# A change to a kernel

A Trainium2 kernel in raw Bass. Each change is traced through the code before it is run; then its result is given, and at the end why.

## The inputs

From the reference program:

~~~python
kernel_name = 'mk_decoder_preln_d1_seqx_r8_5bb291'
~~~

The reference program's inputs, by name, type and shape:

~~~text
x: float32 [8, 256, 128]
ctx_1024: float32 [8, 256, 128]
L0_attn_norm_w: float32 [128]
L0_attn_Wq: float32 [128, 1024]
L0_attn_Wkv: float32 [128, 2048]
L0_attn_Wout: float32 [1024, 128]
L0_attn_Wg: float32 [128, 16]
L0_ffn_Wg: float32 [128, 12]
L0_ffn_Wup: float32 [12, 128, 512]
L0_ffn_bup: float32 [12, 512]
L0_ffn_Wdown: float32 [12, 512, 128]
L0_ffn_bdown: float32 [12, 128]
~~~

## The kernel

This version passes the check below. Parts that the changes do not touch are left out, as marked.

~~~python
from contextlib import ExitStack
import numpy as np
import concourse.bass as bass
from concourse import mybir
F32 = mybir.dt.float32
F32R = mybir.dt.float32r
BF16 = mybir.dt.bfloat16
I32 = mybir.dt.int32
ALU = mybir.AluOpType
ACT = mybir.ActivationFunctionType
AX = mybir.AxisListType
P = 128
B, S, D = 8, 256, 128
T = S // P
NT = B * T
H, DH = 16, 64
PAIRS = H // 2
BLOCKS = 3
RH, RD = 16, 8
HALF = RH * RD * RD // 2
E, HID, TOPK = 12, 512, 3
HC = HID // P
N = B * S
SLOTS = 256
HALVES = SLOTS // P
UNITS = (N * TOPK + E * (P - 1)) // P
EARLY = -(-((B - 2) * S * TOPK - E * (SLOTS - 1)) // SLOTS)
SMALL = E - 1
LATE = -(-(UNITS - HALVES * EARLY - SMALL) // HALVES)
BIG = EARLY + LATE
TILES = BIG + SMALL
DEPTH = 6
CAP = N + SLOTS
PAD = S + SLOTS
ROWS = E * CAP + SLOTS
ROW = D + 2
SKIP = 1 << 20
FOUT = 4
SCALE = DH ** -0.5
NEG = -3.0e38
FOUND = 3.0e38
LN_EPS = 1e-5
RMS_EPS = float(np.finfo(np.float32).eps)
MAGIC = float(0x5F3759DF)
MAX8 = 8
LGW = E + MAX8
def retention_tables():
    half = RD // 2
    base = (np.arange(0, RD, 2, dtype=np.float32) + np.float32(0.4 * RD)) / np.float32(1.4 * RD)
# ... lines 50 to 55 left out
    sign = np.tile([-1.0, 1.0], half)
# ... lines 57 to 61 left out
    return np.stack(out).reshape(4, T, P, D).transpose(2, 0, 1, 3).astype(np.float32).copy()
def bc(ap, dim, n):
    shape = list(ap.shape)
    return ap.unsqueeze(dim).broadcast_to(shape[:dim] + [n] + shape[dim:])
def decoder(nc, x, ctx, norm_w, wq, wkv, wout, wg, f_wg, f_wup, f_bup, f_wdown, f_bdown, tables, out):
    with ExitStack() as stack:
        def sb(name, shape, dt=F32):
            return stack.enter_context(nc.sbuf_tensor(name, shape, dt))
        def bank(name):
            return stack.enter_context(nc.psum_tensor(name, [P, 512], F32))
        def sem(name):
            return stack.enter_context(nc.semaphore(name))
        x_all = sb("x_all", [P, NT, D])
        wq_sb = sb("wq_sb", [P, H * DH])
        wkv_sb = sb("wkv_sb", [P, 2 * H * DH])
# ... lines 77 to 109 left out
        p_sb = sb("p_sb", [P, 2, 2, BLOCKS * P])
        pT = sb("pT", [P, 2, 2, (BLOCKS + 1) * P])
# ... lines 112 to 116 left out
        x2b = sb("x2b", [P, T, D])
# ... lines 118 to 125 left out
        ctx_b = sb("ctx_b", [P, T, D])
# ... lines 127 to 157 left out
        result_row = sb("result_row", [P, T, TOPK], I32)
        packed = sb("packed", [P, T, TOPK, ROW])
        padding = sb("padding", [P, PAD // P, ROW])
# ... lines 161 to 182 left out
        base = sb("base", [P, E + 1])
# ... lines 184 to 190 left out
        row_i = sb("row_i", [P, DEPTH, HALVES], I32)
        weight = sb("weight", [P, DEPTH, HALVES])
        bdn_sb = sb("bdn_sb", [P, E, D])
        with ExitStack() as first:
            def early(name, shape):
                return first.enter_context(nc.sbuf_tensor(name, shape, F32R))
            kv_hi, kv_lo = early("kv_hi", [P, T, 2, HALF]), early("kv_lo", [P, T, 2, HALF])
            wv_hi, wv_lo = early("wv_hi", [P, H * DH]), early("wv_lo", [P, H * DH])
            wqk_hi, wqk_lo = early("wqk_hi", [P, 2, H * DH]), early("wqk_lo", [P, 2, H * DH])
        hT = sb("hT", [P, 2, HC, SLOTS])
        y_in = sb("y_in", [P, TOPK * FOUT * D])
        y_sb = sb("y_sb", [P, DEPTH, HALVES, D])
        wup_hi = sb("wup_hi", [P, 2, HID], F32R)
        wup_lo = sb("wup_lo", [P, 2, HID], F32R)
        xgT_hi = sb("xgT_hi", [P, 2, SLOTS], F32R)
        xgT_lo = sb("xgT_lo", [P, 2, SLOTS], F32R)
        xg = sb("xg", [P, DEPTH, HALVES, ROW])
        sb("rest_of_early", [P, 512])
        y3 = [a[:, 0:TOPK * FOUT * D].rearrange("p (k n d) -> p k n d", k=TOPK, n=FOUT) for a in (
            wkv_sb, y_in,
            p_sb[:, :, :, :].rearrange("p a h k -> p (a h k)"), pT[:, :, :, :].rearrange("p a h k -> p (a h k)"))]
        kv_last = wkv_sb[:, :].rearrange("p (t a n) -> p t a n", t=T, a=2)
        spare = sb("spare", [P, 1])
        spare_p = sb("spare_p", [P, 3 + T * TOPK])
        sc = stack.enter_context(nc.psum_tensor("sc", [P, 3, 512], F32))
        zb = bank("zb")
        tb = [bank("tb_a"), bank("tb_b")]
# ... lines 218 to 221 left out
        def halves(n):
            return HALVES if n < BIG else 1
        def results_before(n):
            return 16 * sum(halves(m) for m in range(n % DEPTH, n, DEPTH))
        def wup_one(n):
            return v_sb[:, n % 2, 0:HID // DH, :].rearrange("p h d -> p (h d)")
        def xgT_one(n):
            return v_sb[:, n % 2, HID // DH:HID // DH + P // DH, :].rearrange("p h d -> p (h d)")
        def place_of(n):
            if n < EARLY:
                return first_plan, n
            return (plan, n - EARLY) if n < BIG else (small_plan, n - BIG)
        def state_bank(b, half):
            return ob if b == B - 1 and half else xb
        def ffn_out(n):
            return ob if n > 1 and n % 2 == 0 else zb
        FIRST, OTHERS = slice(0, P), slice(P, H * DH)
        LAST_CHAIN = 3
        def score_bank(w, h):
            return 1 if h else 2 * w
        def score_place(w, h):
            return score_bank(w, h) - w
        ld_x, ld_xs, ld_wq, ld_wk, ld_wv, ld_wo, ld_n, ld_g, ld_tab, ld_bd, ld_ctx, ld_up, ld_dn, stored = (
            sem(n) for n in ("ld_x", "ld_xs", "ld_wq", "ld_wk", "ld_wv", "ld_wo", "ld_n", "ld_g", "ld_tab", "ld_bd", "ld_ctx", "ld_up", "ld_dn", "stored"))
        ld_e = [sem(f"ld_e{u}") for u in range(DEPTH)]
        scattered = [sem(f"scattered{u}") for u in range(DEPTH)]
        dispatched, padded, ld_y = sem("dispatched"), sem("padded"), [sem(f"ld_y{c}") for c in range(NT // FOUT)]
        consts = sem("consts")
        consts_v = sem("consts_v")
        tables_ready = sem("tables_ready")
        pe_bup, a_bup, a_wqk = sem("pe_bup"), sem("a_bup"), sem("a_wqk")
        stat1 = sem("stat1")
        pe_S, pe_T, pe_PV, pe_Z, pe_XT, pe_G, pe_V, pe_OUT, pe_RET, pe_XN, pe_LG = (
            sem(n) for n in ("pe_S", "pe_T", "pe_PV", "pe_Z", "pe_XT", "pe_G", "pe_V", "pe_OUT",
                             "pe_RET", "pe_XN", "pe_LG"))
        v_nm, v_split, v_xlo, v_rg, v_norm, v_V, v_x1, v_x2, v_xn2, v_ret, v_xc3, v_xn3, v_lg, v_dl, v_xrn, v_chain = (
            sem(n) for n in ("v_nm", "v_split", "v_xlo", "v_rg", "v_norm", "v_V", "v_x1", "v_x2", "v_xn2", "v_ret", "v_xc3", "v_xn3",
                             "v_lg", "v_dl", "v_xrn", "v_chain"))
        a_P, a_PA, a_qk, a_hi_wv, a_PT, a_V, a_xT, a_xN, a_ge, a_xn3T, a_el = (
            sem(n) for n in ("a_P", "a_PA", "a_qk", "a_hi_wv", "a_PT", "a_V", "a_xT", "a_xN", "a_ge", "a_xn3T", "a_el"))
        a_kv, v_kv = sem("a_kv"), sem("v_kv")
        p_kv, p_q, p_sum, p_ret, p_pack, p_keep, p_cell, p_chain = (
            sem(n) for n in ("p_kv", "p_q", "p_sum", "p_ret", "p_pack", "p_keep", "p_cell", "p_chain"))
        pe_CNT, v_hit, v_filled, v_slot, v_pad, v_first, v_plan, v_fin = (sem(n) for n in ("pe_CNT", "v_hit", "v_filled", "v_slot", "v_pad", "v_first", "v_plan", "v_fin"))
        f_row = sem("f_row")
        f_T, f_hi, f_w, f_xg, f_up, f_gelu, f_dn, f_y, f_out = (
            sem(n) for n in ("f_T", "f_hi", "f_w", "f_xg", "f_up", "f_gelu", "f_dn", "f_y", "f_out"))
        xs = nc.dram_tensor("tokens_by_expert", (ROWS, ROW), F32, kind="Internal").ap()
        ys = nc.dram_tensor("results_by_token", (TOPK * N, D), F32, kind="Internal").ap()
        def at(b, per, k):
            if isinstance(b, tuple):
                return b[0] * per + (b[1] * per + k)
            return b * per + k
        def wait(eng, s, value):
            if not isinstance(value, int) or value > 0:
                eng.wait_ge(s, value)
        def back(b):
            return (b[0], b[1] - 1) if isinstance(b, tuple) else b - 1
        def after(b):
            return (b[0], b[1] + 1) if isinstance(b, tuple) else b + 1
        def tile_of(b, t):
            return (b[0] * T + (b[1] * T + t)) if isinstance(b, tuple) else b * T + t
        def lagged(cur, prev, s, lag):
            b = cur if s >= lag else prev
            if b is None:
                return None
            return b, (s - lag) % PAIRS
        block = stack.enter_context(nc.Block())
        @block.sync
        def _(sp):
            x_v = x.rearrange("b (t p) d -> p (b t) d", p=P)
            sp.dma_start(x_all[:, 0:T, :], x_v[:, 0:T, :]).then_inc(ld_x, 16)
            sp.dma_start(wkv_sb[:, 0:H * DH], wkv[:, 0:H * DH]).then_inc(ld_wk, 16)
            sp.dma_start(wkv_sb[:, H * DH:], wkv[:, H * DH:]).then_inc(ld_wv, 16)
            sp.dma_start(x_all[:, T:NT, :], x_v[:, T:NT, :]).then_inc(ld_xs, 16)
            sp.dma_start(tab[:, :, :, :], tables).then_inc(ld_tab, 16)
            sp.dma_start(ctx_b[:, :, :], ctx[0].rearrange("(t p) d -> p t d", p=P)).then_inc(ld_ctx, 16)
            sp.dma_start(wout_sb[:, :, :], wout.rearrange("(c p) d -> p c d", p=P)).then_inc(ld_wo, 16)
            sp.dma_start(fwg_sb[:, :], f_wg).then_inc(ld_wo, 16)
            sp.dma_start(bup_rows[:, :], f_bup.rearrange("e (c p) -> (e c) p", p=P)).then_inc(ld_wo, 16)
            sp.dma_start(bdn_sb[:, :, :], f_bdown.rearrange("(a e) d -> a e d", a=1).broadcast_to([P, E, D])).then_inc(ld_bd, 16)
            sp.dma_start(wup_all[:, :, :], f_wup.rearrange("e d n -> d e n")).then_inc(ld_up, 16)
            for e in range(E):
                sp.dma_start(wdn_all[:, e, :, :], f_wdown[e].rearrange("(c p) d -> p c d", p=P)).then_inc(ld_dn, 16)
            ctx_v = ctx.rearrange("b (t p) d -> b p t d", p=P)
            with sp.Fori(0, B - 1) as i:
                sp.wait_ge(p_kv, at((i, 1), T, 0))
                sp.dma_start(ctx_b[:, :, :], ctx_v[bass.ds(i + 1, 1)].rearrange("a p t d -> p (a t) d")).then_inc(ld_ctx, 16)
            def load(n):
                u = n % DEPTH
                table, k = place_of(n)
                if n >= DEPTH:
                    sp.wait_ge(f_row, n - DEPTH + 1)
                if n - DEPTH >= BIG:
                    sp.wait_ge(f_T, n - DEPTH + 1)
                r = sp.value_load(table[0:1, 0, k:k + 1], min_val=0, max_val=E * CAP)
                if n == 0:
                    sp.wait_ge(pe_Z, B * PAIRS)
                    sp.wait_ge(dispatched, (1 + (B - 2) * T * TOPK) * 16)
                if n == EARLY:
                    sp.wait_ge(dispatched, (1 + B * T * TOPK) * 16)
                sp.dma_start(xg[:, u, 0:halves(n), :], xs[bass.ds(r, halves(n) * P), :].rearrange("(a p) w -> p a w", p=P)).then_inc(ld_e[u], 16)
            sp.wait_ge(v_first, 1)
            for n in range(DEPTH):
                load(n)
            sp.wait_ge(v_pad, 1)
            with sp.Fori(0, E) as i:
                r = sp.value_load(pad_row[0:1, bass.ds(i, 1)], min_val=0, max_val=E * CAP - PAD)
                sp.dma_start(xs[bass.ds(r, PAD), :].rearrange("(a p) w -> p a w", p=P), padding[:, :, :]).then_inc(padded, 16)
            for n in range(DEPTH, EARLY):
                load(n)
            sp.wait_ge(v_plan, 1)
            for n in range(EARLY, TILES):
                if n == BIG - 1:
                    sp.wait_ge(v_plan, 2)
                load(n)
            sp.wait_ge(v_plan, 3)
            reached = [sp.value_load(landed[0:1, u:u + 1], min_val=results_before(BIG + (u - BIG) % DEPTH),
                                     max_val=results_before(TILES + (u - TILES) % DEPTH)) for u in range(DEPTH)]
            for u in range(DEPTH):
                sp.wait_ge(scattered[u], reached[u])
            y_v = ys.rearrange("(k n p) d -> p k n d", k=TOPK, p=P)
            for c in range(NT // FOUT):
                for k in range(TOPK):
                    n = slice(c * FOUT, (c + 1) * FOUT)
                    sp.dma_start(y3[c][:, k, :, :], y_v[:, k, n, :]).then_inc(ld_y[c], 16)
            out_v = out.rearrange("b (t p) d -> p (b t) d", p=P)
            for c in range(NT // FOUT):
                n = slice(c * FOUT, (c + 1) * FOUT)
                sp.wait_ge(f_out, c + 1)
                sp.dma_start(out_v[:, n, :], x_all[:, n, :]).then_inc(stored, 16)
            sp.wait_ge(stored, 16 * (NT // FOUT))
            for u in range(DEPTH):
                sp.wait_ge(scattered[u], results_before(TILES + (u - TILES) % DEPTH))
        @block.gpsimd
        def _(pool):
            pool.memset(ident[:, :], 0.0).then_inc(p_chain, 1)
            pool.wait_ge(p_chain, 1)
            pool.affine_select(out=ident[:, :], in_=ident[:, :], compare_op=ALU.not_equal, fill=1.0, base=0,
                               pattern=[[-1, P]], channel_multiplier=1).then_inc(consts, 1)
            pool.memset(ident16[:, :], 0.0).then_inc(p_chain, 1)
            pool.memset(mask16[:, :, :], 0.0).then_inc(p_chain, 1)
            pool.memset(tri[:, :], 1.0).then_inc(p_chain, 1)
            pool.memset(tri16[:, :], 1.0).then_inc(p_chain, 1)
            pool.memset(upto[:, :, :], 1.0).then_inc(p_chain, 1)
            pool.wait_ge(p_chain, 6)
            pool.affine_select(out=ident16[:, :], in_=ident16[:, :], compare_op=ALU.not_equal, fill=1.0, base=0,
                               pattern=[[-1, P]], channel_multiplier=1).then_inc(consts, 1)
            pool.affine_select(out=mask16[:, :, :], in_=mask16[:, :, :], compare_op=ALU.is_ge, fill=NEG, base=0,
                               pattern=[[0, 2], [-1, P]], channel_multiplier=1).then_inc(consts, 1)
            for m in (tri, tri16):
                pool.affine_select(out=m[:, :], in_=m[:, :], compare_op=ALU.is_ge, fill=0.0, base=0,
                                   pattern=[[1, P]], channel_multiplier=-1).then_inc(consts, 1)
            exact = dict(allow_small_or_imprecise_dtypes=True)
            pool.iota(region[:, :], [[CAP, E]], base=0, channel_multiplier=0, **exact).then_inc(tables_ready, 1)
            pool.iota(steps256[:, :], [[SLOTS, N // SLOTS]], base=0, channel_multiplier=0, **exact).then_inc(tables_ready, 1)
            pool.iota(steps128[:, :], [[P, N // P]], base=0, channel_multiplier=0, **exact).then_inc(tables_ready, 1)
            pool.iota(tau[:, :], [[1, LATE]], base=0, channel_multiplier=0, **exact).then_inc(tables_ready, 1)
            pool.iota(result_row[:, :, :], [[P, T], [N, TOPK]], base=0, channel_multiplier=1).then_inc(tables_ready, 1)
            pool.memset(padding[:, :, 0:D], 0.0)
            pool.memset(padding[:, :, D + 1:ROW], 0.0).then_inc(tables_ready, 1)
            pool.iota(padding[:, :, D:D + 1].bitcast(I32), [[0, PAD // P], [0, 1]], base=SKIP, channel_multiplier=0).then_inc(tables_ready, 1)
            pool.affine_select(out=upto[:, :, :], in_=upto[:, :, :], compare_op=ALU.is_ge, fill=0.0, base=0,
                               pattern=[[1, E], [-1, E]], channel_multiplier=0).then_inc(tables_ready, 1)
            pool.wait_ge(tables_ready, 7)
            pool.dma_start(xs[E * CAP:ROWS, :].rearrange("(a p) w -> p a w", p=P), padding[:, 0:SLOTS // P, :]).then_inc(dispatched, 16)
            pool.memset(spare_p[:, :], 0.0).then_inc(p_cell, 1)
            pool.wait_ge(ld_tab, 16)
            pool.wait_ge(v_split, 5)
            LINKS = 3 + 1 + 3
            BASE = 6
            def rotate(b, link0, src, dst, which):
                c, s = tab[:, 2 * which], tab[:, 2 * which + 1]
                def pairs(a):
                    return a.rearrange("p t (n two) -> p t n two", two=2)
                pool.tensor_tensor(kq1[:, :, :], src[:, :, :], c, ALU.mult).then_inc(p_chain, 1)
                for a, o in ((0, 1), (1, 0)):
                    pool.tensor_tensor(pairs(kq2[:, :, :])[:, :, :, a], pairs(src[:, :, :])[:, :, :, o],
                                       pairs(s)[:, :, :, a], ALU.mult).then_inc(p_chain, 1)
                pool.wait_ge(p_chain, at(b, LINKS, BASE + link0 + 3))
                return pool.tensor_tensor(dst[:, :, :], kq1[:, :, :], kq2[:, :, :], ALU.add)
            def keys(b, at_b, link0):
                pool.wait_ge(ld_ctx, at(b, 16, 16))
                rotate(at_b, link0, ctx_b, kt, 1).then_inc(p_chain, 1)
            def outer(b):
                wait(pool, pe_RET, at(b, 4, 0))
                keys(b, b, 0)
                pool.wait_ge(p_chain, at(b, LINKS, BASE + 4))
                for t in range(T):
                    products(t, kv).then_inc(p_kv, 1)
            def products(t, into):
                k = kt[:, t, :].rearrange("p (h d) -> p h d", h=RH)
                v = ctx_b[:, t, :].rearrange("p (h e) -> p h e", h=RH)
                o = into[:, t, :, :].rearrange("p a (h d e) -> p (a h) d e", d=RD, e=RD)
                return pool.tensor_tensor(o, bc(k, 3, RD), bc(v, 2, RD), ALU.mult)
            def retained(b, t):
                for half in range(2):
                    pool.wait_ge(v_ret, at(b, 4, 2 * t + half + 1))
                    n = 2 * (2 * t + half)
                    q4, q2 = sum4[:, :, :], sum2[:, :, :]
                    pr = prod[:, half, :].rearrange("p (n d) -> p n d", d=RD)
                    pool.tensor_tensor(q4, pr[:, :, 0:4], pr[:, :, 4:8], ALU.add).then_inc(p_sum, 1)
                    pool.wait_ge(p_sum, at(b, 8, n + 1))
                    pool.tensor_tensor(q2, q4[:, :, 0:2], q4[:, :, 2:4], ALU.add).then_inc(p_sum, 1)
                    pool.wait_ge(p_sum, at(b, 8, n + 2))
                    pool.tensor_tensor(ret[:, t, half * 64:(half + 1) * 64], q2[:, :, 0], q2[:, :, 1], ALU.add).then_inc(p_ret, 1)
            def queries(b, link0=4):
                if b == B - 2:
                    pool.wait_ge(p_chain, at(b, LINKS, BASE + link0))
                pool.wait_ge(v_xn2, at(b, 1, 1))
                rotate(b, link0, xn2, qt, 0).then_inc(p_q, 1)
            def carry(n):
                return pool.tensor_tensor(spare_p[:, n:n + 1], tri[:, 0:1], tri[:, 0:1], ALU.mult)
            def pack(b):
                pool.wait_ge(v_xn3, at(b, 1, 1))
                wait(pool, dispatched, at(b, 16 * T * TOPK, 16))
                carry(0)
                for t in range(T):
                    ins = pool.tensor_copy(packed[:, t, :, 0:D], bc(xn3[:, t, :], 1, TOPK))
                ins.then_inc(p_pack, 1)
            def send(b, n):
                t, k = divmod(n, TOPK)
                pool.indirect_dma_start(
                    out=xs, out_offset=bass.IndirectOffsetOnAxis(ap=slot_i[:, t, k:k + 1], axis=0),
                    in_=packed[:, t, k, :], in_offset=None).then_inc(dispatched, 16)
            def begin(b):
                if b == B - 1:
                    pool.wait_ge(padded, E * 16)
                pool.wait_ge(v_slot, at(b, 1, 1))
                pool.wait_ge(p_pack, at(b, 1, 1))
                carry(1)
            def dispatch(b):
                begin(b)
                for n in range(T * TOPK):
                    send(b, n)
            def keep(b):
                pool.wait_ge(v_x2, at(b, 1, 1))
                carry(2)
                pool.tensor_copy(x_all[:, bass.ds(tile_of(b, 0), T), :], x2b[:, :, :]).then_inc(p_keep, 1)
            def first_half(b, cur):
                begin(b)
                send(b, 0)
                pool.wait_ge(v_norm, at(cur, PAIRS, 1))
                carry(4)
                send(b, 1)
                pool.wait_ge(v_nm, at(cur, PAIRS, 4))
                carry(5)
                send(b, 2)
            def batch(b, older):
                queries(b)
                if older is not None:
                    send(older, 3)
                for t in range(T):
                    retained(b, t)
                    if older is not None:
                        send(older, 4 + t)
                keep(b)
                pack(b)
                outer(after(b))
                first_half(b, after(after(b)))
            outer(0)
            batch(0, None)
            with pool.Fori(0, B - 3) as i:
# ... lines 485 to 487 left out
            send(B - 3, 3)
            retained(B - 2, 0)
            send(B - 3, 4)
            retained(B - 2, 1)
            send(B - 3, 5)
            products(0, kv_last).then_inc(p_kv, 1)
            keep(B - 2)
            products(1, kv_last).then_inc(p_kv, 1)
            pack(B - 2)
            def scatter(n):
                u = n % DEPTH
                pool.wait_ge(p_cell, n + 1)
                pool.wait_ge(f_y, n + 1)
                carry(3).then_inc(p_cell, 1)
                for a in range(halves(n)):
                    pool.indirect_dma_start(
                        out=ys, out_offset=bass.IndirectOffsetOnAxis(ap=row_i[:, u, a:a + 1], axis=0),
                        in_=y_sb[:, u, a, :], in_offset=None,
                        bounds_check=TOPK * N - 1, oob_is_err=False).then_inc(scattered[u], 16)
            begin(B - 2)
            for n in range(3):
                send(B - 2, n)
            queries(B - 1)
            send(B - 2, 3)
            retained(B - 1, 0)
            scatter(0)
            send(B - 2, 4)
            keep(B - 1)
            send(B - 2, 5)
            scatter(1)
            pack(B - 1)
            dispatch(B - 1)
            for n in range(2, TILES):
                scatter(n)
        @block.scalar
        def _(act):
# ... lines 524 to 526 left out
            def high_q(c):
                act.activation(wqk_hi[:, 0, c], wq_sb[:, c], ACT.Copy, scale=SCALE).then_inc(a_wqk, 1)
            def high_k(c):
                act.activation(wqk_hi[:, 1, c], wkv_sb[:, c], ACT.Copy).then_inc(a_wqk, 1)
            def xT_out(b):
                act.wait_ge(pe_XT, at(b, 1, 1))
                act.activation(xN[:, :], zb[:, S:2 * S], ACT.Copy, scale=normw_sb[:, 0:1])
                act.activation(xN_hi[:, :], zb[:, S:2 * S], ACT.Copy, scale=normw_sb[:, 0:1]).then_inc(a_xN, 1)
            def next_x(b):
                act.wait_ge(v_xlo, at(b, 1, 1))
                if b != 0:
                    act.wait_ge(pe_Z, at(back(b), PAIRS, PAIRS))
                act.activation(xT_hi[:, :], xN_hi[:, :], ACT.Copy)
                act.activation(xT_lo[:, :], xN_lo[:, :], ACT.Copy).then_inc(a_xT, 1)
            def qk_out(b, s):
                act.wait_ge(pe_Z, at(b, PAIRS, s + 1))
                act.activation(qk[:, :, :].rearrange("p h j -> p (h j)"), zb[:, :], ACT.Copy).then_inc(a_qk, 1)
            def probs(b, s):
                act.wait_ge(v_nm, at(b, PAIRS, s + 1))
                w = s % 2
                for h in (1, 0):
                    k, n = score_bank(w, h), score_place(w, h)
                    act.activation(p_sb[:, w, h, 0:P], sc[:, k, S:S + P], ACT.Exp, bias=nmx[:, w, 0, n:n + 1],
                                   accum_out=total[:, w, 0, h:h + 1])
                    act.activation(p_sb[:, w, h, P:3 * P], sc[:, k, 0:S], ACT.Exp, bias=nmx[:, w, 1, n:n + 1],
                                   accum_out=total[:, w, 1, h:h + 1]).then_inc(a_PA if h else a_P, 1)
            def pT_out(b, s):
                act.wait_ge(pe_T, at(b, PAIRS, s + 1))
                wait(act, v_norm, at(b, PAIRS, s - 1))
                for h in range(2):
                    ins = act.activation(pT[:, s % 2, h, :], tb[h][:, :], ACT.Copy)
                ins.then_inc(a_PT, 1)
            def v_out(b, n, src, t, half):
                act.wait_ge(pe_V, at(b, 4, n))
                act.activation(v_sb[:, t, half * 8:half * 8 + 8, 0:DH], src[:, :].rearrange("p (h d) -> p h d", h=8), ACT.Copy).then_inc(a_V, 1)
            def kv_high(b, t):
                act.wait_ge(p_kv, at(b, T, t + 1))
                act.activation(kv_hi[:, t, :, :], kv[:, t, :, :], ACT.Copy).then_inc(a_kv, 1)
# ... lines 565 to 623 left out
            def gelu(n):
                for j in range(2):
                    act.wait_ge(f_up, 2 * n + j + 1)
                    w = halves(n) * P
                    for m in range(2):
                        c = 2 * j + m
                        ins = act.activation(hT[:, n % 2, c, 0:w], ffn_up[n % 2][j][:, m * w:(m + 1) * w],
                                             ACT.Gelu, bias=bup_sb[:, bass.ds(expert[n], 1), c:c + 1].rearrange("p a c -> p (a c)"))
                    ins.then_inc(f_gelu, 1)
# ... lines 633 to 644 left out
            def tokens_high(n):
                act.wait_ge(f_T, n + 1)
                to = xgT_hi[:, n % 2, :] if n < BIG else xgT_one(n)
                act.activation(to, ffn_T[:, 0:halves(n) * P], ACT.Copy).then_inc(f_hi, 1)
            def tile(n):
                if n + 1 < TILES:
                    up_high(n + 1)
                    tokens_high(n + 1)
                gelu(n)
# ... lines 654 to 667 left out
            def x_T(b):
                pe.wait_ge(v_xrn, at(b, 1, 1))
                for t in range(T):
                    ins = pe.transpose(zb[:, S + t * P:S + (t + 1) * P], xrn[:, t, :], ident[:, :])
                ins.then_inc(pe_XT, 1)
            def split_product(o, lhs, rhs, last):
                for n, (l, m) in enumerate(((0, 0), (0, 1), (1, 0))):
                    ins = pe.matmul(o, lhs[l], rhs[m], start=(n == 0), stop=(last and n == 2), skip_group_check=True)
                return ins
# ... lines 677 to 737 left out
            def expert_biases():
                pe.wait_ge(ld_wo, 48)
                pe.wait_ge(a_V, 1)
                pe.transpose(xb[:, 0:E * HC], bup_rows[:, :], ident[0:E * HC, 0:E * HC]).then_inc(pe_bup, 1)
            def gates(b, older):
                if older is not None:
                    pe.wait_ge(v_lg, at(older, 1, 1))
                else:
                    pe.wait_ge(ld_g, 16)
                for t in range(T):
                    ins = pe.matmul(xb[:, 32 + t * H:32 + (t + 1) * H], xN[:, t * P:(t + 1) * P], wg_sb[:, :], start=True, stop=True)
                ins.then_inc(pe_G, 1)
# ... lines 750 to 798 left out
            def ffn_in(b):
                pe.wait_ge(v_xc3, at(b, 1, 1))
                pe.wait_ge(v_ret, at(b, 4, 4))
                for t in range(T):
                    ins = pe.transpose(xb[:, t * P:(t + 1) * P], xc3[:, t, :], ident[:, :])
                ins.then_inc(pe_XN, 1)
            def logits(b):
                pe.wait_ge(a_xn3T, at(b, 1, 1))
                for t in range(T):
                    ins = pe.matmul(xb[:, t * E:(t + 1) * E], xn3T[:, t * P:(t + 1) * P], fwg_sb[:, :], start=True, stop=True)
                ins.then_inc(pe_LG, 1)
            def counts(cur, b):
                pe.wait_ge(v_hit, at(b, 1, 1))
                if cur is not None:
                    pe.wait_ge(a_ge, at(cur, 1, 1))
                o = [xb[:, 64 + n * E:64 + (n + 1) * E] for n in range(3)]
                pe.matmul(o[0], tri16[:, :], hit16[:, 0, :], start=True, stop=True)
                pe.matmul(o[1], ones16[:, :], hit16[:, 0, :], start=True, stop=False)
                pe.matmul(o[1], tri16[:, :], hit16[:, 1, :], start=False, stop=True)
                pe.matmul(o[2], ones16[:, :], hit16[:, 0, :], start=True, stop=False)
                pe.matmul(o[2], ones16[:, :], hit16[:, 1, :], start=False, stop=True).then_inc(pe_CNT, 1)
# ... lines 820 to 854 left out
            def batch(cur, prev, nxt):
                for s in range(1, PAIRS):
                    step(cur, prev, nxt, None, s)
                step(nxt, cur, None, prev, 0)
# ... lines 859 to 944 left out
        def _(dve):
# ... lines 946 to 952 left out
            def rsqrt(link, out_, val, n):
                y, a, t = nwy[:, 0:n], nwa[:, 0:n], nwt[:, 0:n]
                link(dve.tensor_single_scalar(t.bitcast(I32), val.bitcast(I32), 1, ALU.logical_shift_right))
                link(dve.tensor_scalar(y.bitcast(I32), t.bitcast(I32), -1.0, MAGIC, ALU.mult, ALU.add))
                for k in range(3):
                    link(dve.scalar_tensor_tensor(a, y, -0.5, y, ALU.mult, ALU.mult))
                    link(dve.scalar_tensor_tensor(t, a, 1.0, val, ALU.mult, ALU.mult))
                    link(dve.scalar_tensor_tensor(y if k < 2 else out_, t, 1.5, y, ALU.add, ALU.mult))
            n1 = [0]
            def link1(ins):
                n1[0] += 1
                ins.then_inc(stat1, 1)
                dve.wait_ge(stat1, n1[0])
            def first_stats(a, z):
                for n in range(a, z):
                    ins = dve.bn_stats(st6[:, n, :], x_all[:, n, :])
                return ins
            def first_moments(a, z):
                for n in range(a, z):
                    ins = dve.bn_aggr(mv[:, n, :], st6[:, n, :])
                return ins
            def first_scale(a, z):
                link1(dve.tensor_scalar(ms[:, a:z], mv[:, a:z, 1], 1.0 + RMS_EPS, LN_EPS * RMS_EPS, ALU.mult, ALU.add))
                rsqrt(link1, rs1[:, a:z], ms[:, a:z], z - a)
# ... lines 977 to 980 left out
            CHAIN = 50
            sent = [0]
            def chain(i=None):
                def link(ins, carry=False):
                    sent[0] += 1
                    ins.then_inc(v_chain, 1)
                    dve.wait_ge(v_chain, sent[0] if i is None else i * CHAIN + sent[0])
                    if carry:
                        dve.memset(spare[:, :], 0.0)
                return link
            def norm_in(b):
                wait(dve, pe_XT, at(b, 1, 0))
                for t in range(T):
                    n = tile_of(b, t)
                    ins = dve.tensor_scalar(xrn[:, t, :], x_all[:, bass.ds(n, 1), :].rearrange("p a d -> p (a d)"),
                                            mv[:, bass.ds(n, 1), 0], rs1[:, bass.ds(n, 1)], ALU.subtract, ALU.mult)
                ins.then_inc(v_xrn, 1)
            def maxima(b, s):
                dve.wait_ge(pe_S, at(b, PAIRS, s + 1))
                w = s % 2
                dve.tensor_reduce(nmx[:, w, 0, :], sc[:, w:w + 2, S:S + P], AX.X, ALU.max, negate=True)
                dve.tensor_reduce(nmx[:, w, 1, :], sc[:, w:w + 2, 0:S], AX.X, ALU.max, negate=True).then_inc(v_nm, 1)
            def x_low(b):
                dve.wait_ge(a_xN, at(b, 1, 1))
                dve.tensor_tensor(xN_lo[:, :], xN[:, :], xN_hi[:, :], ALU.subtract).then_inc(v_xlo, 1)
            def ratio(b, s, link):
                if s == 0:
                    dve.wait_ge(a_ge, at(b, 1, 1))
                    link(dve.tensor_scalar(gate1[:, :, :], gexp[:, :, :], 1.0, None, ALU.add))
                    link(dve.reciprocal(gate[:, :, :], gate1[:, :, :]))
                dve.wait_ge(a_P, at(b, PAIRS, s + 1))
                link(dve.reciprocal(rr[:, :, :], total[:, s % 2, :, :]))
                dve.tensor_tensor(rg[:, s % 2, :, :].rearrange("p t (h d) -> p t h d", h=2), bc(rr[:, :, :], 3, DH),
                                  bc(gate[:, :, 2 * s:2 * s + 2], 3, DH), ALU.mult).then_inc(v_rg, 1)
            def scale_out(b, s):
                dve.wait_ge(pe_PV, at(b, PAIRS, s + 1))
                dve.tensor_tensor(oT[:, s, :, :], ob[:, 0:S].rearrange("p (t i) -> p t i", t=T),
                                  pT[:, s % 2, :, BLOCKS * P:], ALU.mult).then_inc(v_norm, 1)
            def v_out(b, n, src, t, half):
                dve.wait_ge(pe_V, at(b, 4, n))
                dve.tensor_copy(v_sb[:, t, half * 8:half * 8 + 8, 0:DH], src[:, :].rearrange("p (h d) -> p h d", h=8)).then_inc(v_V, 1)
# ... lines 1022 to 1031 left out
            def deviation(link, dst):
                link(dve.tensor_scalar(dst[:, :], bmv[:, :, 1], LN_EPS, None, ALU.add))
                rsqrt(link, dst[:, :], dst[:, :], T)
            def first_residual(b, link):
                dve.wait_ge(pe_OUT, at(b, 1, 1))
                ins = dve.tensor_tensor(x1b[:, :, :], x_all[:, bass.ds(tile_of(b, 0), T), :],
                                        xb[:, 0:S].rearrange("p (t d) -> p t d", t=T), ALU.add)
                ins.then_inc(v_x1, 1)
                dve.wait_ge(v_x1, at(b, 1, 1))
                centre(link, x1b, xn2).then_inc(v_xn2, 1)
            def kv_low(b, t):
                dve.wait_ge(a_kv, at(b, T, t + 1))
                dve.tensor_tensor(kv_lo[:, t, :, :], kv[:, t, :, :], kv_hi[:, t, :, :], ALU.subtract).then_inc(v_kv, 1)
            def read_state(b, t, half):
                n = 2 * t + half
                dve.wait_ge(pe_RET, at(b, 4, n + 1))
                if n == 0:
                    dve.wait_ge(p_q, at(b, 1, 1))
                if n >= 2:
                    dve.wait_ge(p_ret, at(b, 4, n - 1))
                q = qt[:, t, half * 64:(half + 1) * 64].rearrange("p (h d) -> p h d", h=8)
                dve.tensor_tensor(prod[:, half, :].rearrange("p (h e d) -> p h e d", h=8, e=RD),
                                  state_bank(b, half)[:, :].rearrange("p (h d e) -> p h e d", h=8, d=RD),
                                  bc(q, 2, RD), ALU.mult).then_inc(v_ret, 1)
            def add_state(t, half, link):
                link(dve.tensor_reduce(ret[:, t, half * 64:(half + 1) * 64], prod[:, half, :].rearrange("p (n d) -> p n d", d=RD), AX.X, ALU.add))
            def second_residual(b, link):
                dve.wait_ge(p_ret, at(b, 4, 4 if b != B - 1 else 2))
                for t in range(T):
                    ins = dve.scalar_tensor_tensor(x2b[:, t, :], ret[:, t, :], brs[:, t:t + 1], x1b[:, t, :], ALU.mult, ALU.add)
                ins.then_inc(v_x2, 1)
                dve.wait_ge(v_x2, at(b, 1, 1))
                centre(link, x2b, xc3).then_inc(v_xc3, 1)
            def scale_third():
                for t in range(T):
                    ins = dve.tensor_scalar(xn3[:, t, :], xc3[:, t, :], brs3[:, t:t + 1], None, ALU.mult)
                ins.then_inc(v_xn3, 1)
            def route_a(b, link):
                dve.wait_ge(pe_LG, at(b, 1, 1))
                dve.tensor_tensor(lg[:, :, 0:E], xb[:, 0:T * E].rearrange("p (t e) -> p t e", t=T),
                                  bc(brs3[:, :], 2, E), ALU.mult).then_inc(v_lg, 1)
                dve.wait_ge(consts_v, 3)
                dve.wait_ge(v_lg, at(b, 1, 1))
                for t in range(T):
                    ins = dve.max(top[:, t, :], lg[:, t, :])
                link(ins)
                dve.tensor_tensor(dl[:, :, :], lg[:, :, 0:E], bc(top[:, :, 0], 2, E), ALU.subtract).then_inc(v_dl, 1)
            def choose(link):
                link(dve.tensor_copy(pick[:, :, 0:TOPK], top[:, :, 0:TOPK]), carry=True)
                for t in range(T):
                    ins = dve.match_replace(rep[:, t, :], pick[:, t, :], lg[:, t, :], FOUND)
                link(ins)
                dve.tensor_single_scalar(hit16[:, :, :], rep[:, :, 0:E], FOUND, ALU.is_equal).then_inc(v_hit, 1)
                link(dve.tensor_single_scalar(hit[:, :, :], rep[:, :, 0:E], FOUND, ALU.is_equal))
# ... lines 1086 to 1153 left out
            def batch(cur, prev, nxt, link):
                for s in range(2, PAIRS):
                    step(cur, prev, nxt, None, s, link)
                    if s == 2 and nxt is not None:
                        norm_in(nxt)
                for s in range(2):
                    step(nxt, cur, None, prev, s, link)
            def low_q(c):
                dve.scalar_tensor_tensor(wqk_lo[:, 0, c], wq_sb[:, c], SCALE, wqk_hi[:, 0, c], ALU.mult, ALU.subtract).then_inc(v_split, 1)
            def low_k(c):
                dve.tensor_tensor(wqk_lo[:, 1, c], wkv_sb[:, c], wqk_hi[:, 1, c], ALU.subtract).then_inc(v_split, 1)
# ... lines 1165 to 1190 left out
            M = N // SLOTS
            def tile_ends(link, todo):
                link(dve.tensor_tensor(uptot[:, :, :], upto[:, :, :], bc(todo, 1, E), ALU.mult))
                link(dve.tensor_reduce(ends[:, :], uptot[:, :, :], AX.X, ALU.add))
# ... lines 1195 to 1217 left out
            def late_plan(link):
                link(dve.scalar_tensor_tensor(count[:, :], filled[:, :], float(-P), region[:, :], ALU.add, ALU.subtract))
                link(dve.tensor_tensor(more[:, :, :], bc(count[:, :], 2, M), bc(steps256[:, :], 1, E), ALU.is_gt))
                link(dve.tensor_reduce(whole[:, :], more[:, :, :], AX.X, ALU.add))
                link(dve.tensor_tensor(tiles_of[:, :], whole[:, :], used[:, :], ALU.subtract))
                tile_ends(link, tiles_of[:, :])
                tile_rows(link, whole[:, :], LATE, plan, SLOTS).then_inc(v_plan, 1)
            def small_units(link):
                link(dve.tensor_tensor(count[:, :], filled[:, :], region[:, :], ALU.subtract))
                link(dve.tensor_tensor(more128[:, :, :], bc(count[:, :], 2, N // P), bc(steps128[:, :], 1, E), ALU.is_gt))
                link(dve.tensor_reduce(units[:, :], more128[:, :, :], AX.X, ALU.add))
                link(dve.tensor_tensor(ahead[:, :], tiles_of[:, :], ends[:, :], ALU.subtract))
                link(dve.tensor_scalar(ahead[:, :], ahead[:, :], float(LATE), 0.0, ALU.add, ALU.max))
                link(dve.tensor_tensor(ahead[:, :], ahead[:, :], tiles_of[:, :], ALU.min))
                link(dve.tensor_tensor(used[:, :], used[:, :], ahead[:, :], ALU.add))
                link(dve.scalar_tensor_tensor(tiles_of[:, :], used[:, :], float(-HALVES), units[:, :], ALU.mult, ALU.add))
            def small_rows(link):
                tile_ends(link, tiles_of[:, :])
                link(tile_rows(link, units[:, :], E, small_plan, P))
                dve.tensor_tensor(plan[:, 0, LATE - 1:LATE], plan[:, 0, LATE - 1:LATE], small_plan[:, 0, SMALL:E], ALU.min).then_inc(v_plan, 1)
            def tiles_held(link):
                link(dve.tensor_scalar(real[:, :], tau[:, 0:E], ends[:, E - 1:E], None, ALU.is_lt))
                link(dve.memset(real[:, SMALL:E], 0.0))
                link(dve.tensor_reduce(held[:, :], real[:, :].rearrange("p (g u) -> p u g", u=DEPTH), AX.X, ALU.add))
                for u in range(DEPTH):
                    j = (u - BIG) % DEPTH
                    ins = dve.tensor_scalar(landed[:, u:u + 1], held[:, j:j + 1], 16.0, float(results_before(BIG + j)), ALU.mult, ALU.add)
                ins.then_inc(v_plan, 1)
# ... lines 1246 to 1272 left out
            def results(n):
                u = n % DEPTH
                if n == 0:
                    dve.wait_ge(ld_bd, 16)
                dve.wait_ge(f_dn, n + 1)
                h = halves(n)
                link(dve.tensor_tensor(y_sb[:, u, 0:h, :], ffn_out(n)[:, 0:h * D].rearrange("p (a d) -> p a d", a=h),
                                  bdn_sb[:, bass.ds(expert[n], 1), :].broadcast_to([P, h, D]), ALU.add))
                for a in range(h):
                    ins = dve.tensor_scalar(y_sb[:, u, a, :], y_sb[:, u, a, :], weight[:, u, a:a + 1], None, ALU.mult)
                ins.then_inc(f_y, 1)
# ... lines 1284 to 1322 left out
                    small_units(link)
                if n == EARLY + 1:
                    small_rows(link)
                if n == EARLY + 2:
                    tiles_held(link)
            results(TILES - 1)
            fin = [0]
            def linkp(ins):
                fin[0] += 1
                ins.then_inc(v_fin, 1)
                dve.wait_ge(v_fin, fin[0])
            dve.wait_ge(p_keep, B)
            for c in range(NT // FOUT):
                dve.wait_ge(ld_y[c], 16 * TOPK)
                n = slice(c * FOUT, (c + 1) * FOUT)
                for k in range(TOPK):
                    ins = dve.tensor_tensor(x_all[:, n, :], x_all[:, n, :], y3[c][:, k, :, :], ALU.add)
                    if k < TOPK - 1:
                        linkp(ins)
                ins.then_inc(f_out, 1)
_INS = ['x', 'ctx_1024', 'L0_attn_norm_w', 'L0_attn_Wq', 'L0_attn_Wkv', 'L0_attn_Wout', 'L0_attn_Wg', 'L0_ffn_Wg',
        'L0_ffn_Wup', 'L0_ffn_bup', 'L0_ffn_Wdown', 'L0_ffn_bdown']
def kernel(**inputs):
    import concourse.bacc as bacc
    from concourse.bass_utils import run_bass_kernel_spmd
    nc = bacc.Bacc("TRN2", target_bir_lowering=False, num_devices=1)
    arrays, args = {}, []
    for name in _INS:
        arrays[f"in_{name}"] = np.ascontiguousarray(inputs[name])
    arrays["in_tables"] = retention_tables()
    for name, a in arrays.items():
        args.append(nc.dram_tensor(name, a.shape, mybir.dt.from_np(a.dtype), kind="ExternalInput").ap())
    args.append(nc.dram_tensor("out_0", (B, S, D), F32, kind="ExternalOutput").ap())
    decoder(nc, *args)
    r = run_bass_kernel_spmd(nc, [arrays], core_ids=[0])
    return r.results[0]["out_0"]
~~~

## The check

Each version is built for the chip and then run in the instruction-level simulator with its race detector on. The run must end, and the outputs must be finite and agree with the reference within bounds. A version can fail by a data race, a semaphore race, a deadlock, NaN or inf, wrong values, a read of memory that it has not written, or a refusal by the build. The simulator fills memory that was never written with NaN and refuses most reads of bytes that still belong to an earlier tile.

## Change 1, to the kernel above

~~~diff
--- before.py
+++ after.py
@@ -34,7 +34,6 @@
 PAD = S + SLOTS
 ROWS = E * CAP + SLOTS
 ROW = D + 2
-SKIP = 1 << 20
 FOUT = 4
 SCALE = DH ** -0.5
 NEG = -3.0e38
@@ -198,7 +197,7 @@
             wv_hi, wv_lo = early("wv_hi", [P, H * DH]), early("wv_lo", [P, H * DH])
             wqk_hi, wqk_lo = early("wqk_hi", [P, 2, H * DH]), early("wqk_lo", [P, 2, H * DH])
         hT = sb("hT", [P, 2, HC, SLOTS])
-        y_in = sb("y_in", [P, TOPK * FOUT * D])
+        sb("rest_of_state", [P, TOPK * FOUT * D])
         y_sb = sb("y_sb", [P, DEPTH, HALVES, D])
         wup_hi = sb("wup_hi", [P, 2, HID], F32R)
         wup_lo = sb("wup_lo", [P, 2, HID], F32R)
@@ -206,9 +205,7 @@
         xgT_lo = sb("xgT_lo", [P, 2, SLOTS], F32R)
         xg = sb("xg", [P, DEPTH, HALVES, ROW])
         sb("rest_of_early", [P, 512])
-        y3 = [a[:, 0:TOPK * FOUT * D].rearrange("p (k n d) -> p k n d", k=TOPK, n=FOUT) for a in (
-            wkv_sb, y_in,
-            p_sb[:, :, :, :].rearrange("p a h k -> p (a h k)"), pT[:, :, :, :].rearrange("p a h k -> p (a h k)"))]
+        odd_sums = wkv_sb[:, :].rearrange("p (n d) -> p n d", n=NT)
         kv_last = wkv_sb[:, :].rearrange("p (t a n) -> p t a n", t=T, a=2)
         spare = sb("spare", [P, 1])
         spare_p = sb("spare_p", [P, 3 + T * TOPK])
@@ -245,7 +242,7 @@
             sem(n) for n in ("ld_x", "ld_xs", "ld_wq", "ld_wk", "ld_wv", "ld_wo", "ld_n", "ld_g", "ld_tab", "ld_bd", "ld_ctx", "ld_up", "ld_dn", "stored"))
         ld_e = [sem(f"ld_e{u}") for u in range(DEPTH)]
         scattered = [sem(f"scattered{u}") for u in range(DEPTH)]
-        dispatched, padded, ld_y = sem("dispatched"), sem("padded"), [sem(f"ld_y{c}") for c in range(NT // FOUT)]
+        dispatched, padded, cleared, kept, ld_y = sem("dispatched"), sem("padded"), sem("cleared"), sem("kept"), [sem(f"ld_y{c}") for c in range(NT // FOUT)]
         consts = sem("consts")
         consts_v = sem("consts_v")
         tables_ready = sem("tables_ready")
@@ -260,14 +257,14 @@
         a_P, a_PA, a_qk, a_hi_wv, a_PT, a_V, a_xT, a_xN, a_ge, a_xn3T, a_el = (
             sem(n) for n in ("a_P", "a_PA", "a_qk", "a_hi_wv", "a_PT", "a_V", "a_xT", "a_xN", "a_ge", "a_xn3T", "a_el"))
         a_kv, v_kv = sem("a_kv"), sem("v_kv")
-        p_kv, p_q, p_sum, p_ret, p_pack, p_keep, p_cell, p_chain = (
-            sem(n) for n in ("p_kv", "p_q", "p_sum", "p_ret", "p_pack", "p_keep", "p_cell", "p_chain"))
+        p_kv, p_q, p_sum, p_ret, p_pack, p_cell, p_chain = (
+            sem(n) for n in ("p_kv", "p_q", "p_sum", "p_ret", "p_pack", "p_cell", "p_chain"))
         pe_CNT, v_hit, v_filled, v_slot, v_pad, v_first, v_plan, v_fin = (sem(n) for n in ("pe_CNT", "v_hit", "v_filled", "v_slot", "v_pad", "v_first", "v_plan", "v_fin"))
         f_row = sem("f_row")
         f_T, f_hi, f_w, f_xg, f_up, f_gelu, f_dn, f_y, f_out = (
             sem(n) for n in ("f_T", "f_hi", "f_w", "f_xg", "f_up", "f_gelu", "f_dn", "f_y", "f_out"))
         xs = nc.dram_tensor("tokens_by_expert", (ROWS, ROW), F32, kind="Internal").ap()
-        ys = nc.dram_tensor("results_by_token", (TOPK * N, D), F32, kind="Internal").ap()
+        ys = [nc.dram_tensor(f"sums_of_{name}_tiles", (N + PAD, D), F32, kind="Internal").ap() for name in ("even", "odd")]
         def at(b, per, k):
             if isinstance(b, tuple):
                 return b[0] * per + (b[1] * per + k)
@@ -304,9 +301,19 @@
             for e in range(E):
                 sp.dma_start(wdn_all[:, e, :, :], f_wdown[e].rearrange("(c p) d -> p c d", p=P)).then_inc(ld_dn, 16)
             ctx_v = ctx.rearrange("b (t p) d -> b p t d", p=P)
-            with sp.Fori(0, B - 1) as i:
-                sp.wait_ge(p_kv, at((i, 1), T, 0))
-                sp.dma_start(ctx_b[:, :, :], ctx_v[bass.ds(i + 1, 1)].rearrange("a p t d -> p (a t) d")).then_inc(ld_ctx, 16)
+            kept_v = ys[0][0:N, :].rearrange("(b t p) d -> b p t d", t=T, p=P)
+            def keep(b):
+                sp.wait_ge(v_x2, at(b, 1, 1))
+                to = kept_v[b] if isinstance(b, int) else kept_v[bass.ds(b[0], 1)].rearrange("a p t d -> p (a t) d")
+                sp.dma_start(to, x2b[:, :, :]).then_inc(kept, 16)
+            sp.wait_ge(tables_ready, 8)
+            sp.dma_start(ys[1].rearrange("(n p) d -> p n d", p=P), bc(padding[:, 0, 0:D], 1, (N + PAD) // P)).then_inc(cleared, 16)
+            sp.wait_ge(p_kv, T)
+            sp.dma_start(ctx_b[:, :, :], ctx_v[1]).then_inc(ld_ctx, 16)
+            with sp.Fori(0, B - 2) as i:
+                sp.wait_ge(p_kv, at((i, 2), T, 0))
+                sp.dma_start(ctx_b[:, :, :], ctx_v[bass.ds(i + 2, 1)].rearrange("a p t d -> p (a t) d")).then_inc(ld_ctx, 16)
+                keep((i, 0))
             def load(n):
                 u = n % DEPTH
                 table, k = place_of(n)
@@ -324,12 +331,14 @@
             sp.wait_ge(v_first, 1)
             for n in range(DEPTH):
                 load(n)
+            keep(B - 2)
             sp.wait_ge(v_pad, 1)
             with sp.Fori(0, E) as i:
                 r = sp.value_load(pad_row[0:1, bass.ds(i, 1)], min_val=0, max_val=E * CAP - PAD)
                 sp.dma_start(xs[bass.ds(r, PAD), :].rearrange("(a p) w -> p a w", p=P), padding[:, :, :]).then_inc(padded, 16)
             for n in range(DEPTH, EARLY):
                 load(n)
+            keep(B - 1)
             sp.wait_ge(v_plan, 1)
             for n in range(EARLY, TILES):
                 if n == BIG - 1:
@@ -340,11 +349,10 @@
                                      max_val=results_before(TILES + (u - TILES) % DEPTH)) for u in range(DEPTH)]
             for u in range(DEPTH):
                 sp.wait_ge(scattered[u], reached[u])
-            y_v = ys.rearrange("(k n p) d -> p k n d", k=TOPK, p=P)
             for c in range(NT // FOUT):
-                for k in range(TOPK):
-                    n = slice(c * FOUT, (c + 1) * FOUT)
-                    sp.dma_start(y3[c][:, k, :, :], y_v[:, k, n, :]).then_inc(ld_y[c], 16)
+                n = slice(c * FOUT, (c + 1) * FOUT)
+                for sums, to in zip(ys, (x_all, odd_sums)):
+                    sp.dma_start(to[:, n, :], sums[0:N, :].rearrange("(n p) d -> p n d", p=P)[:, n, :]).then_inc(ld_y[c], 16)
             out_v = out.rearrange("b (t p) d -> p (b t) d", p=P)
             for c in range(NT // FOUT):
                 n = slice(c * FOUT, (c + 1) * FOUT)
@@ -377,10 +385,10 @@
             pool.iota(steps256[:, :], [[SLOTS, N // SLOTS]], base=0, channel_multiplier=0, **exact).then_inc(tables_ready, 1)
             pool.iota(steps128[:, :], [[P, N // P]], base=0, channel_multiplier=0, **exact).then_inc(tables_ready, 1)
             pool.iota(tau[:, :], [[1, LATE]], base=0, channel_multiplier=0, **exact).then_inc(tables_ready, 1)
-            pool.iota(result_row[:, :, :], [[P, T], [N, TOPK]], base=0, channel_multiplier=1).then_inc(tables_ready, 1)
+            pool.iota(result_row[:, :, :], [[P, T], [0, TOPK]], base=0, channel_multiplier=1).then_inc(tables_ready, 1)
             pool.memset(padding[:, :, 0:D], 0.0)
             pool.memset(padding[:, :, D + 1:ROW], 0.0).then_inc(tables_ready, 1)
-            pool.iota(padding[:, :, D:D + 1].bitcast(I32), [[0, PAD // P], [0, 1]], base=SKIP, channel_multiplier=0).then_inc(tables_ready, 1)
+            pool.iota(padding[:, :, D:D + 1].bitcast(I32), [[P, PAD // P], [0, 1]], base=N, channel_multiplier=1).then_inc(tables_ready, 1)
             pool.affine_select(out=upto[:, :, :], in_=upto[:, :, :], compare_op=ALU.is_ge, fill=0.0, base=0,
                                pattern=[[1, E], [-1, E]], channel_multiplier=0).then_inc(tables_ready, 1)
             pool.wait_ge(tables_ready, 7)
@@ -454,10 +462,6 @@
                 begin(b)
                 for n in range(T * TOPK):
                     send(b, n)
-            def keep(b):
-                pool.wait_ge(v_x2, at(b, 1, 1))
-                carry(2)
-                pool.tensor_copy(x_all[:, bass.ds(tile_of(b, 0), T), :], x2b[:, :, :]).then_inc(p_keep, 1)
             def first_half(b, cur):
                 begin(b)
                 send(b, 0)
@@ -475,7 +479,6 @@
                     retained(b, t)
                     if older is not None:
                         send(older, 4 + t)
-                keep(b)
                 pack(b)
                 outer(after(b))
                 first_half(b, after(after(b)))
@@ -491,19 +494,24 @@
             retained(B - 2, 1)
             send(B - 3, 5)
             products(0, kv_last).then_inc(p_kv, 1)
-            keep(B - 2)
             products(1, kv_last).then_inc(p_kv, 1)
             pack(B - 2)
             def scatter(n):
                 u = n % DEPTH
                 pool.wait_ge(p_cell, n + 1)
+                if n == 0:
+                    pool.wait_ge(cleared, 16)
+                    pool.wait_ge(kept, 16 * (B - 2))
+                if n == EARLY:
+                    pool.wait_ge(kept, 16 * B)
+                if n > 1:
+                    pool.wait_ge(scattered[(n - 2) % DEPTH], results_before(n - 2 + DEPTH))
                 pool.wait_ge(f_y, n + 1)
                 carry(3).then_inc(p_cell, 1)
                 for a in range(halves(n)):
                     pool.indirect_dma_start(
-                        out=ys, out_offset=bass.IndirectOffsetOnAxis(ap=row_i[:, u, a:a + 1], axis=0),
-                        in_=y_sb[:, u, a, :], in_offset=None,
-                        bounds_check=TOPK * N - 1, oob_is_err=False).then_inc(scattered[u], 16)
+                        out=ys[n % 2], out_offset=bass.IndirectOffsetOnAxis(ap=row_i[:, u, a:a + 1], axis=0),
+                        in_=y_sb[:, u, a, :], in_offset=None, compute_op=ALU.add).then_inc(scattered[u], 16)
             begin(B - 2)
             for n in range(3):
                 send(B - 2, n)
@@ -512,7 +520,6 @@
             retained(B - 1, 0)
             scatter(0)
             send(B - 2, 4)
-            keep(B - 1)
             send(B - 2, 5)
             scatter(1)
             pack(B - 1)
@@ -1057,6 +1064,7 @@
                 link(dve.tensor_reduce(ret[:, t, half * 64:(half + 1) * 64], prod[:, half, :].rearrange("p (n d) -> p n d", d=RD), AX.X, ALU.add))
             def second_residual(b, link):
                 dve.wait_ge(p_ret, at(b, 4, 4 if b != B - 1 else 2))
+                wait(dve, kept, at(b, 16, 0))
                 for t in range(T):
                     ins = dve.scalar_tensor_tensor(x2b[:, t, :], ret[:, t, :], brs[:, t:t + 1], x1b[:, t, :], ALU.mult, ALU.add)
                 ins.then_inc(v_x2, 1)
@@ -1326,20 +1334,10 @@
                 if n == EARLY + 2:
                     tiles_held(link)
             results(TILES - 1)
-            fin = [0]
-            def linkp(ins):
-                fin[0] += 1
-                ins.then_inc(v_fin, 1)
-                dve.wait_ge(v_fin, fin[0])
-            dve.wait_ge(p_keep, B)
             for c in range(NT // FOUT):
-                dve.wait_ge(ld_y[c], 16 * TOPK)
+                dve.wait_ge(ld_y[c], 16 * 2)
                 n = slice(c * FOUT, (c + 1) * FOUT)
-                for k in range(TOPK):
-                    ins = dve.tensor_tensor(x_all[:, n, :], x_all[:, n, :], y3[c][:, k, :, :], ALU.add)
-                    if k < TOPK - 1:
-                        linkp(ins)
-                ins.then_inc(f_out, 1)
+                dve.tensor_tensor(x_all[:, n, :], x_all[:, n, :], odd_sums[:, n, :], ALU.add).then_inc(f_out, 1)
 _INS = ['x', 'ctx_1024', 'L0_attn_norm_w', 'L0_attn_Wq', 'L0_attn_Wkv', 'L0_attn_Wout', 'L0_attn_Wg', 'L0_ffn_Wg',
         'L0_ffn_Wup', 'L0_ffn_bup', 'L0_ffn_Wdown', 'L0_ffn_bdown']
 def kernel(**inputs):
~~~

### Trace

**1. Hunks in order.**
- `SKIP` goes.
- `y_in` becomes an unnamed buffer of the same size. `y3` becomes `odd_sums`, a view of `wkv_sb`.
- Semaphores `cleared` and `kept` are added; `p_keep` goes.
- `ys` becomes two DRAM tensors `(N + PAD, D)`.
- SP clears `ys[1]`, peels one ctx load, and stores x2b into `ys[0]` through `keep`. The final loads go to `x_all` and `odd_sums`.
- `result_row` drops the k stride; padding row numbers become N + 128a + p.
- Pool loses `keep`. `scatter` gains waits, parity and `compute_op=ALU.add`, and loses its bounds check.
- DVE `second_residual` waits on `kept`; the final sum is one add per chunk.

**2. Space and shapes.** SBUF is unchanged, since the replacement buffer equals `y_in`. `odd_sums` needs 16 * 128 = 2048 columns, and `wkv_sb` has 2 * 16 * 64 = 2048. Net growth is one semaphore. `wkv_sb` was already reused as a result buffer after `kv_last`; the new load follows the scatter waits, hence all of the last batch's routing. No fault.

**3. Clear of ys[1].** `tables_ready` gets five iotas, the padding memset, the padding iota and the affine_select: 8, matching `sp.wait_ge(tables_ready, 8)`. The first padding memset carries no increment, but every Q7 core runs its share in order, so the later completions cover it. The source has shape [128, 20, 128] with a repeated dimension, and the Trainium skill allows a DMA source to repeat. The destination covers 2560 rows, each once. `pool.wait_ge(cleared, 16)` at scatter 0 orders it before tile 1.

**4. ctx loop.** Peeled: p_kv >= 2, load ctx[1]. Trip 0: p_kv >= 4, load ctx[2], keep(0) at v_x2 >= 1. Trip 3: p_kv >= 10, ctx[5], keep(3). Trip 5: p_kv >= 14, ctx[7], keep(5). These are the thresholds of the old loop. Could keep(i) block a ctx load that Pool needs? p_kv of 2(i+2) means outer(i+1) ran, after `pack(i)`, which awaits v_xn3 of i, itself after v_x2 of i. So keep(i) is ready when reached.

**5. x2b reuse.** `second_residual(b)` waits kept >= 16b; keep(b-1) supplies that. The next keep is issued only after v_x2 of b, so no two keeps are in flight on `kept`, and the shared-semaphore hazard cannot occur. This closes the WAR formerly held by Pool order.

**6. Deadlock at the tail?** second_residual(7) needs keep(6), which SP issues after load(0..5). Load 0 needs v_first, pe_Z = 64 and dispatched = 37 * 16. The sends of batch 5 finish after retained(6, 1); Q/K projections of batch 7 precede its residual. The DVE place of v_first is in left-out lines (early_plan), so no cycle is shown. keep(7) follows load(6), which needs f_row >= 1 from tile 0. Only scatter 7 needs kept = 128, so nothing printed closes a loop.

**7. Scatter order.** EARLY = ceil(1548/256) = 7; LATE = 17; BIG = 24; TILES = 35. For n = 2, scattered[0] >= results_before(6) = 32, both halves of tile 0. For n = 8, scattered[0] >= results_before(12) = 64, tiles 0 and 6. For n = 34, scattered[2] >= results_before(38) counts 2, 8, 14, 20, 26, 32: four big, two small, 16 * 10 = 160, with tile 38 excluded. Each parity is therefore fully serialised, as the Trainium skill requires of accumulating DMAs on the same bytes.

**8. Duplicates inside a tile.** Halves a = 0 and 1 run together. A tile holds one expert, so its real tokens differ. Padding ids run N..N+511 over 512 consecutive rows, and the tail region uses N..N+255. Any 256-row window has distinct ids, all below 2560, so dropping the bounds check is safe.

**9. keep against scatter.** Tiles 0..6 hold batches 0..5, and scatter 0 waits kept >= 96. Tile 7 onward waits kept >= 128. Keeps 6 and 7 write rows of other batches. For ys[0] rows below N, initialisation precedes each add.

**10. Who writes ys[0] rows N..2559?** `kept_v = ys[0][0:N, :]` covers only 0..2047. The clear is `ys[1].rearrange(...)`, over all 20 blocks of ys[1] alone. No other line writes ys[0] but the accumulating scatter. Do even tiles ever name rows from N up? Padding carries `base=N`, and partly filled or dummy tiles send these row numbers through `row_i` (its filling lies in lines left out, but the old SKIP travelled the same way). Small tiles 24, 26, ..., 34 are even; experts' tails of under 128 rows and dummy tiles at row E*CAP land there. Previously SKIP exceeded `bounds_check=TOPK * N - 1`, so those rows touched no DRAM.

**11. What that add does.** The Trainium skill states that an accumulate reads its destination and writes it later. Here the destination was never written: it reads NaN fill, and NaN plus a zero-weighted row stores NaN. Does it reach the output? `sums[0:N, :]` excludes these rows, so out stays finite. The read itself still happens, and reading memory not written is a named failure. Whether the simulator objects to an accumulate's destination is the uncertain part.

**12. Final sum.** ld_y[c] receives two DMAs and DVE waits 32. Dummy scatters still in flight touch rows from N up, disjoint from the loads. x_all's earlier readers precede v_x2 of batch 7 and hence the scatters from tile 7 on. One add of even (with residual) and odd sums gives the result.

**13. Weighing.** Ordering and counts close. The open fault is the read-modify-write of ys[0] rows N and above, which no line initialises, while the twin tensor is cleared in full. The forecast is a read of never-written memory in an even tile with padding; the main doubt is that the NaN stays outside the output rows.

Verdict before the run: it reads memory that it has not written, or goes out of bounds (chance of passing: 42 in 100).

### Result

The version passed the check. It also gave the right result on a Trainium2 chip.

## Why change 1 passed

A near version failed with a data race:

~~~text
RaceCondition: Single-core race (core 0)
WRITE(wqk_lo) without proper synchronization with prior op WRITE(spare_p) which is Pool instruction #27, but this WRITE is only synchronized with Pool instructions through #25.
Prior Instruction I-782 :  PL Memset out=[dt.float32@spare_p_set:[[9, 128], [1, 9]]] mode=Const constant=0  update:S[p_cell]++1
[cut]
~~~

From that version to this one:

~~~diff
--- before.py
+++ after.py
@@ -198,4 +198,5 @@
             wqk_hi, wqk_lo = early("wqk_hi", [P, 2, H * DH]), early("wqk_lo", [P, 2, H * DH])
         hT = sb("hT", [P, 2, HC, SLOTS])
+        sb("rest_of_state", [P, TOPK * FOUT * D])
         y_sb = sb("y_sb", [P, DEPTH, HALVES, D])
         wup_hi = sb("wup_hi", [P, 2, HID], F32R)
~~~

The easiest thing to break is the layout after `first` closes. The buffers opened in `first` are freed there: 2 × 8192 bytes for kv, 2 × 4096 for wv and 2 × 8192 for wqk, 40960 per partition. Those declared next reuse that space in order: hT 8192, the placeholder 6144, y_sb 6144, wup 8192, xgT 4096, xg 6240 and `rest_of_early` 2048, in all 41056. So `spare` starts 96 bytes past the freed space, and `spare_p` follows it.

Dropping `y_in` with nothing in its place ends that run at 34912, inside `wqk_lo` (32768 to 40960). The message names exactly that pair, `WRITE(wqk_lo)` against `WRITE(spare_p)`, and its nine-wide memset matches `3 + T * TOPK`. Pool issues that memset before `pool.wait_ge(v_split, 5)`, and the message says the write of `wqk_lo`, which DVE makes in `low_q` and `low_k`, is synchronised only through Pool #25. Adding `sb("rest_of_state", [P, TOPK * FOUT * D])` is the whole difference. The deciding rule, that two unordered writes must not share bytes, comes from the message; the offsets follow from the code, with in-order reuse inferred. In the passing kernel `y_in` held this place.

The accumulation is ordered by the `cleared`, `kept` and `scattered` waits. The rows from N up of `ys[0]`, which no printed line initialises, stay out through `sums[0:N, :]`.

The trace in hindsight. What step 10 says of the printed lines stands; steps 11 and 13 went wrong. They turned the uncleared rows of `ys[0]` into a forecast of a read of never-written memory, although step 11 had itself shown that `sums[0:N, :]` keeps them out of the output. The forecast leaned on a refusal of an accumulate onto NaN-filled DRAM, which step 11 had itself called uncertain. The run shows no refusal; whether an even tile named such rows is not printed. The passing version still leaves those rows uninitialised.

Step 2 closed "SBUF is unchanged, since the replacement buffer equals `y_in`" as a space question and never asked why a buffer that no line uses is declared. Adding the printed shapes after `first` gives 41056 against 40960 and shows that the buffer keeps `spare_p` off `wqk_lo`. The counts in steps 3, 4, 6 and 7 recount correctly.

To carry over. When a change removes or replaces a buffer declared after a closed allocation scope, add up the offsets of what follows it and check that no early-written buffer slides onto a freed one still in use. An accumulate onto unwritten rows should be followed to whether anything reads those rows.
